# A change to a kernel

A Trainium2 kernel in raw Bass. Each change is traced through the code before it is run; then its result is given, and at the end why.

## The inputs

The reference program's inputs, by name, type and shape:

~~~text
r_bottom_mlp_out: float32 [2048, 128]
ids: int32 [2048, 27]
tbl_0: float32 [1000, 128]
tbl_1: float32 [12500, 128]
tbl_2: float32 [1000, 128]
tbl_3: float32 [1000, 128]
tbl_4: float32 [125000, 128]
tbl_5: float32 [1000, 128]
tbl_6: float32 [1250, 128]
tbl_7: float32 [1250, 128]
tbl_8: float32 [1000, 128]
tbl_9: float32 [1250, 128]
tbl_10: float32 [1000, 128]
tbl_11: float32 [12500, 128]
tbl_12: float32 [1000, 128]
tbl_13: float32 [12500, 128]
tbl_14: float32 [1000, 128]
tbl_15: float32 [1250, 128]
tbl_16: float32 [1250, 128]
tbl_17: float32 [1000, 128]
tbl_18: float32 [1000, 128]
tbl_19: float32 [12500, 128]
tbl_20: float32 [1250, 128]
tbl_21: float32 [1250, 128]
tbl_22: float32 [1250, 128]
tbl_23: float32 [12500, 128]
tbl_24: float32 [1000, 128]
tbl_25: float32 [1250, 128]
tbl_26: float32 [1000, 128]
W_top1: float32 [607, 512]
b_top1: float32 [512]
W_top2: float32 [512, 256]
b_top2: float32 [256]
W_top3: float32 [256, 1]
~~~

## The kernel

This version passes the check below.

~~~python
import concourse.bass as bass
from concourse import mybir
from contextlib import ExitStack
BATCH, FEATURES, D = 2048, 27, 128
SMALL_VOCAB = 1000
ONEHOT_TABLES = 8
BLOCK, HALF, TILE = 512, 256, 128
BLOCKS, TILES = BATCH // BLOCK, BLOCK // TILE
PAD = 32
GROUP = 4
JG = BLOCK // GROUP
PG = FEATURES - 1
PAIRS = FEATURES * PG // 2
CHUNK = PAIRS // 3
H1, H2 = 512, 256
HIGH, LOW = 0, 1
def slots(vocabs):
    onehot = [f for f in range(FEATURES) if vocabs[f] == SMALL_VOCAB][:ONEHOT_TABLES]
    gathered = [f for f in range(FEATURES) if f not in onehot]
    return gathered, onehot
def pair_rows(order):
    rows = []
    for g in range(PG):
        for f in range(g + 1, FEATURES):
            a, b = max(order[f], order[g]), min(order[f], order[g])
            rows.append(D + a * (a - 1) // 2 + b)
    return rows
def dlrm_tower(nc, bottom, ids, ids_onehot, tables, w_bottom_a, w_pairs, w_bottom_b, b1, w2, b2, w3, out):
    fp32, fp32r, i32 = mybir.dt.float32, mybir.dt.float32r, mybir.dt.int32
    ALU = mybir.AluOpType
    ACT = mybir.ActivationFunctionType
    gathered, onehot = slots([t.shape[0] for t in tables])
    NG, NO = len(gathered), len(onehot)
    VB = 8
    VP = SMALL_VOCAB // VB
    VP_A = VP // 16 * 16
    FQ = 4
    TQ = (NG + FQ - 1) // FQ
    RAWS = 5
    OP = NO // 2
    assert NO % 2 == 0 and VP <= 128
    def hot_use(half, p):
        return [("hot", half, p)]
    def tile_use(t):
        return [("tile", t, u) for u in range(TQ)]
    BUILD_ORDER = (hot_use(0, 0) + hot_use(0, 1) + tile_use(0) + hot_use(0, 2) + hot_use(0, 3) + tile_use(1)
                   + tile_use(2)[0:2] + hot_use(1, 0) + tile_use(2)[2:3] + hot_use(1, 1) + tile_use(2)[3:4]
                   + hot_use(1, 2) + tile_use(2)[4:5] + hot_use(1, 3) + tile_use(3))
    BUILDS = len(BUILD_ORDER)
    assert OP == 4 and TQ == 5 and BUILDS % 2 == 0
    def bank_slots(u):
        return range(u * FQ, min((u + 1) * FQ, NG))
    def nth(*use):
        return BUILD_ORDER.index(use)
    def tile_end(t):
        return nth("tile", t, TQ - 1) + 1
    def hot_end(half, p):
        return nth("hot", half, p) + 1
    HOTS = 2 * 2 * NO
    GB = 8
    GU = TILE // GROUP // GB
    GRAMS = TILES * GU
    GC = GROUP * PG
    RB = 4
    RG = (PG + RB - 1) // RB
    M1, M2 = H1 // 128, H2 // 128
    USE_R, USE_G, USE_X = 0, 1, 1 + RG
    USE_1 = USE_X + 3
    USE_2 = USE_1 + M1
    USE_Y = USE_2 + M2
    DENSE = USE_Y + 1
    reader = ["dve"] + ["dve" if u % 2 == 0 else "act" for u in range(RG)] + ["dve"] * 3 + ["dve"] * M1 + ["act"] * M2 + ["act"]
    HIGHS = 1 + 3 + M1
    assert DENSE % 2 == 0 and len(reader) == DENSE
    def read_by(engine, upto):
        return reader[:upto].count(engine)
    ctx = ExitStack()
    with ctx:
        def sb(name, shape, dt):
            return ctx.enter_context(nc.sbuf_tensor(name, shape, dt))
        def sem(name):
            return ctx.enter_context(nc.semaphore(name))
        KIB = 1024
        arena_at = (nc.sbuf_base + 31) // 32 * 32
        arena = sb("arena", [128, 20 * KIB // 4], fp32)
        weight_arena_at = (nc.sbuf_base + 31) // 32 * 32
        weight_arena = sb("weight_arena", [128, 12 * KIB // 4], fp32)
        def in_arena(name, shape, dt, at):
            return nc.alloc_sbuf_tensor_at(name, shape, dt, offset=arena_at + at)
        def in_weight_arena(name, shape, dt, at):
            return nc.alloc_sbuf_tensor_at(name, shape, dt, offset=weight_arena_at + at)
        raw = in_arena("raw", [128, RAWS, VB * D], fp32, 0)
        w1p_raw = in_weight_arena("w1p_raw", [CHUNK, 3, H1], fp32, 0)
        w1b_raw = in_weight_arena("w1b_raw", [128, H1], fp32, 6 * KIB)
        w2_raw = in_weight_arena("w2_raw", [128, M1, H2], fp32, 8 * KIB)
        pairT = in_weight_arena("pairT", [CHUNK, 2, 3, BLOCK], fp32r, 0)
        gram = in_arena("gram", [128, PG, JG], fp32, 0)
        h1 = in_arena("h1", [128, 2, M1, BLOCK], fp32r, 0)
        h2 = in_arena("h2", [128, M2, BLOCK], fp32, 16 * KIB)
        embT = sb("embT", [128, HALF, PAD], fp32)
        rows = sb("rows", [128, 2, NG * D], fp32)
        idx = sb("idx", [128, TILES, FEATURES], i32)
        table = sb("table", [128, NO, 2, VB * D], fp32r)
        id_raw = sb("id_raw", [128, 2, 2, HALF], i32)
        hot = sb("hot", [128, 2, 2, VB // 2, HALF], fp32r)
        vocab_i = sb("vocab_i", [128, VB], i32)
        vocab = sb("vocab", [128, VB], fp32)
        ident = sb("ident", [128, 128], fp32)
        packed = sb("packed", [128, GROUP, PAIRS], fp32)
        w1b_more = packed[:, 0:2, 0:H1 // 2]
        bot = sb("bot", [128, GROUP, D], fp32)
        botT = sb("botT", [128, 2, BLOCK], fp32r)
        w1p = sb("w1p", [CHUNK, 2, 3, H1], fp32r)
        w1b = sb("w1b", [128, 2, H1], fp32r)
        w2s = sb("w2s", [128, 2, M1, H2], fp32r)
        w3s = sb("w3s", [128, M2], fp32)
        b1s = sb("b1s", [128, M1], fp32)
        b2s = sb("b2s", [128, M2], fp32)
        y = sb("y", [128, GROUP], fp32)
        ps_build = [ctx.enter_context(nc.psum_tensor(f"ps_build{i}", [128, 512], fp32)) for i in range(2)]
        ps_gram = [ctx.enter_context(nc.psum_tensor(f"ps_gram{i}", [128, 1024], fp32)) for i in range(2)]
        ps_dense = [ctx.enter_context(nc.psum_tensor(f"ps_dense{i}", [128, 512], fp32)) for i in range(2)]
        consts_made = sem("consts_made")
        weights_in = sem("weights_in")
        idx_in = [sem(f"idx_in{t}") for t in range(TILES)]
        rows_in = [[sem(f"rows_in{s}_{u}") for u in range(TQ)] for s in range(2)]
        raw_in = [sem(f"raw_in{s}") for s in range(RAWS)]
        id_in = [sem(f"id_in{s}") for s in range(2)]
        bot_in = sem("bot_in")
        pad_set = sem("pad_set")
        table_high = sem("table_high")
        table_low = sem("table_low")
        w1b_added = sem("w1b_added")
        weights_high = sem("weights_high")
        weights_low = sem("weights_low")
        loads_begun = sem("loads_begun")
        gathers_begun = sem("gathers_begun")
        hot_made = sem("hot_made")
        hot_used = sem("hot_used")
        built = sem("built")
        emb_done = sem("emb_done")
        grammed = sem("grammed")
        gram_dve = sem("gram_dve")
        gram_act = sem("gram_act")
        densed = sem("densed")
        relu_done = sem("relu_done")
        high_made = sem("high_made")
        dense_dve = sem("dense_dve")
        dense_act = sem("dense_act")
        dve_step = sem("dve_step")
        out_done = sem("out_done")
        dense_read = {"dve": dense_dve, "act": dense_act}
        WEIGHT_LOADS = 7
        FIRST_STEPS = [(0, (0, 1), 0), (1, (0,), 1), (1, (1,), 2), (2, (0,), 3), (2, (1,), 4), (3, (0, 1), None)]
        def second_steps(half):
            return [(u, (0, 1), u - 1 if half == 0 and u in (1, 2) else None) for u in range(GU)]
        def gram_pieces(t, u, k):
            src = ps_gram[u % 2][PAD * k:PAD * (k + 1), :].rearrange("p (h c) -> p h c", h=2)
            src = src[:, :, 0:GB // 2 * GC].rearrange("p h (g c) -> p c h g", g=GB // 2)[:, k * PG:(k + 1) * PG]
            j = (t * GU + u) * GB
            dst = gram[PAD * k:PAD * (k + 1), :, j:j + GB].rearrange("p f (h g) -> p f h g", h=2)
            return dst, src
        def pack_pieces(u):
            for g in range(u * RB, min((u + 1) * RB, PG)):
                n = PG - g
                at = PAIRS - n * (n + 1) // 2
                src = ps_dense[(USE_G + u) % 2][:, (g % RB) * 128:(g % RB + 1) * 128]
                yield packed[:, :, at:at + n], src.rearrange("p (k f) -> p k f", k=GROUP)[:, :, g + 1:FEATURES]
        block = ctx.enter_context(nc.Block())
        @block.sync
        def _(sp):
            def load_idx(at, t):
                sp.dma_start(idx[:, t, :], ids[bass.ds(at, BLOCK), :][t * TILE:(t + 1) * TILE, :]).then_inc(idx_in[t], 16)
            def load_ids(at, n):
                half, p = n // OP, n % OP
                src = ids_onehot[2 * p:2 * p + 2, bass.ds(at, BLOCK)][:, half * HALF:(half + 1) * HALF]
                sp.dma_start(id_raw[:, n % 2, :, :], src.unsqueeze(0).broadcast_to([128, 2, HALF])).then_inc(id_in[n % 2], 16)
            def load_bottom(at):
                src = bottom[bass.ds(at, BLOCK), :].rearrange("(j k) d -> j k d", k=GROUP)
                sp.dma_start(bot[:, :, :], src).then_inc(bot_in, 16)
            def load_table(q):
                src = tables[onehot[q]].rearrange("(p v) d -> p (v d)", v=VB)
                sp.dma_start(raw[0:VP_A, q % RAWS, :], src[0:VP_A, :]).then_inc(raw_in[q % RAWS], 16)
                sp.dma_start(raw[VP_A:VP, q % RAWS, :], src[VP_A:VP, :]).then_inc(raw_in[q % RAWS], 16)
            def store(i, at):
                sp.wait_ge(dense_act, read_by("act", DENSE) * (i + 1))
                sp.sem_inc(loads_begun, 1)
                sp.dma_start(out[bass.ds(at, BLOCK), :].rearrange("(j k) o -> j (k o)", k=GROUP), y[:, :]).then_inc(out_done, 16)
            load_idx(0, 0)
            load_ids(0, 0)
            load_table(0)
            load_table(1)
            load_ids(0, 1)
            load_table(2)
            load_table(3)
            load_idx(0, 1)
            load_table(4)
            load_idx(0, 2)
            load_idx(0, 3)
            for q in range(RAWS, NO):
                sp.wait_ge(table_low, q - RAWS + 1)
                load_table(q)
            load_bottom(0)
            for n in range(2, 2 * OP):
                sp.wait_ge(hot_made, 4 * (n - 1))
                load_ids(0, n)
            with sp.Fori(1, BLOCKS) as i:
                at = sp.snap(i * BLOCK)
                before = sp.snap(i * BLOCK - BLOCK)
                def next_idx(t):
                    for u in range(TQ):
                        sp.wait_ge(rows_in[t % 2][u], 16 * len(bank_slots(u)) * (2 * i - 1 + t // 2))
                        sp.sem_inc(loads_begun, 1)
                    load_idx(at, t)
                def next_ids(n):
                    sp.wait_ge(hot_made, HOTS * i + 4 * (n - 1))
                    sp.sem_inc(loads_begun, 1)
                    load_ids(at, n)
                next_idx(0)
                next_idx(1)
                next_idx(2)
                next_ids(0)
                next_ids(1)
                next_idx(3)
                sp.wait_ge(densed, DENSE * (i - 1) + USE_R + 1)
                sp.sem_inc(loads_begun, 1)
                load_bottom(at)
                for n in range(2, OP + 1):
                    next_ids(n)
                store(i - 1, before)
                for n in range(OP + 1, 2 * OP):
                    next_ids(n)
            store(BLOCKS - 1, BATCH - BLOCK)
            sp.wait_ge(out_done, 16 * BLOCKS)
        @block.gpsimd
        def _(pool):
            nc.gpsimd.iota(vocab_i[:, :], pattern=[[1, VB]], base=0, channel_multiplier=VB).then_inc(consts_made, 1)
            nc.gpsimd.memset(ident[:, :], 0.0).then_inc(consts_made, 1)
            pool.wait_ge(consts_made, 2)
            nc.gpsimd.affine_select(out=ident[:, :], in_=ident[:, :], compare_op=ALU.not_equal, fill=1.0, base=0,
                                    pattern=[[-1, 128]], channel_multiplier=1).then_inc(consts_made, 1)
            def gather(i, t):
                pool.wait_ge(idx_in[t], 16 * (i + 1))
                for u in range(TQ):
                    if t >= 2:
                        pool.wait_ge(built, BUILDS * i + nth("tile", t - 2, u) + 1)
                    elif not (isinstance(i, int) and i == 0):
                        pool.wait_ge(built, BUILDS * (i - 1) + nth("tile", t + 2, u) + 1)
                    pool.sem_inc(gathers_begun, 1)
                    for s in bank_slots(u):
                        f = gathered[s]
                        nc.gpsimd.indirect_dma_start(
                            rows[:, t % 2, s * D:(s + 1) * D], None, tables[f],
                            bass.IndirectOffsetOnAxis(idx[:, t, f:f + 1], 0)).then_inc(rows_in[t % 2][u], 16)
            for t in range(TILES):
                gather(0, t)
            with pool.Fori(1, BLOCKS) as i:
                for t in range(TILES):
                    gather(i, t)
        @block.vector
        def _(dve):
            def low_part(dst, whole, high):
                return nc.vector.tensor_tensor(dst, whole, high.bitcast(fp32), ALU.subtract)
            def split_table(q):
                dve.wait_ge(table_high, q + 1)
                low_part(table[0:VP, q, LOW, :], raw[0:VP, q % RAWS, :], table[0:VP, q, HIGH, :]).then_inc(table_low, 1)
            def make_hot(i, half, p, parts=range(4)):
                n = half * OP + p
                first = isinstance(i, int) and i == 0
                if 0 in parts:
                    dve.wait_ge(id_in[n % 2], 16 * (OP * i + n // 2 + 1))
                for part in parts:
                    q, v0 = part // 2, part % 2
                    if n > 0 and part < 3:
                        dve.wait_ge(hot_used, 3 * (2 * OP * i + n - 1) + part + 1)
                    elif n > 0:
                        dve.wait_ge(built, BUILDS * i + hot_end((n - 1) // OP, (n - 1) % OP))
                    elif not first and part < 3:
                        dve.wait_ge(hot_used, 3 * (2 * OP * i - 1) + part + 1)
                    elif not first:
                        dve.wait_ge(built, BUILDS * (i - 1) + hot_end(1, OP - 1))
                    for v in range(VB // 2):
                        row = v0 * VB // 2 + v
                        last = nc.vector.tensor_scalar(hot[0:VP, q, v0, v, :], id_raw[0:VP, n % 2, q, :],
                                                       vocab[0:VP, row:row + 1], None, ALU.is_equal)
                    last.then_inc(hot_made, 1)
            def empty_gram(i, t, u):
                dve.wait_ge(grammed, GRAMS * i + t * GU + u + 1)
                for k in (0, 1):
                    last = nc.vector.tensor_copy(*gram_pieces(t, u, k))
                last.then_inc(gram_dve, 1)
            def pairs_of_half(i, half, next_hot):
                for n in range(2 * GU):
                    empty_gram(i, 2 * half + n // GU, n % GU)
                    if next_hot and n % 2:
                        make_hot(*next_hot, [n // 2])
            def dense_low(i, w, high_n, dst, high, rows_used=128):
                dve.wait_ge(high_made, HIGHS * i + high_n + 1)
                low_part(dst, ps_dense[w % 2][0:rows_used, :], high).then_inc(dense_dve, 1)
            def pack(i, u):
                dve.wait_ge(densed, DENSE * i + USE_G + u + 1)
                for dst, src in pack_pieces(u):
                    last = nc.vector.tensor_copy(dst, src)
                last.then_inc(dense_dve, 1)
            def dense(i, hots):
                dense_low(i, USE_R, 0, botT[:, LOW, :], botT[:, HIGH, :])
                for u in range(0, RG, 2):
                    pack(i, u)
                    hots(1, u // 2)
                for c in range(3):
                    dense_low(i, USE_X + c, 1 + c, pairT[:, LOW, c, :], pairT[:, HIGH, c, :], CHUNK)
                hots(2, 0)
                for m in range(M1):
                    if m < 3:
                        hots(2, m + 1)
                    dense_low(i, USE_1 + m, 4 + m, h1[:, LOW, m, :], h1[:, HIGH, m, :])
            def add_w1b():
                dve.wait_ge(weights_in, 16 * WEIGHT_LOADS)
                halves = w1b_raw[:, :].rearrange("p (a b) -> p a b", a=2)
                nc.vector.tensor_tensor(halves, halves, w1b_more, ALU.add).then_inc(w1b_added, 1)
            def split_weights():
                dve.wait_ge(weights_high, 3)
                low_part(w1p[:, LOW, :, :], w1p_raw[:, :, :], w1p[:, HIGH, :, :]).then_inc(weights_low, 1)
                low_part(w1b[:, LOW, :], w1b_raw[:, :], w1b[:, HIGH, :]).then_inc(weights_low, 1)
                low_part(w2s[:, LOW, :, :], w2_raw[:, :, :], w2s[:, HIGH, :, :]).then_inc(weights_low, 1)
            def block_work(i, more):
                if not (isinstance(i, int) and i == 0):
                    make_hot(i, 0, 3)
                pairs_of_half(i, 0, (i, 1, 0))
                for p in range(1, OP):
                    make_hot(i, 1, p)
                if isinstance(i, int) and i == 0:
                    add_w1b()
                    split_weights()
                pairs_of_half(i, 1, (i + 1, 0, 0) if more else None)
            nc.vector.memset(embT[:, :, FEATURES:PAD], 0.0).then_inc(pad_set, 1)
            dve.wait_ge(consts_made, 1)
            nc.vector.tensor_copy(vocab[:, :], vocab_i[:, :]).then_inc(dve_step, 1)
            dve.wait_ge(dve_step, 1)
            make_hot(0, 0, 0)
            split_table(0)
            split_table(1)
            for p in range(1, OP):
                make_hot(0, 0, p, [0])
                split_table(2 * p)
                make_hot(0, 0, p, [1])
                split_table(2 * p + 1)
                make_hot(0, 0, p, [2, 3])
            block_work(0, True)
            with dve.Fori(1, BLOCKS - 1) as i:
                dense(i - 1, lambda p, part: make_hot(i, 0, p, [part]))
                block_work(i, True)
            dense(BLOCKS - 2, lambda p, part: make_hot(BLOCKS - 1, 0, p, [part]))
            block_work(BLOCKS - 1, False)
            dense(BLOCKS - 1, lambda p, part: None)
        @block.scalar
        def _(act):
            def load_weights():
                for dst, src in ((w1b_raw[:, :], w_bottom_a), (w1b_more, w_bottom_b.rearrange("p (a b) -> p a b", a=2)),
                                 (w1p_raw[:, :, :], w_pairs.rearrange("(c p) h -> p c h", c=3)),
                                 (w2_raw[:, :, :], w2.rearrange("(c p) h -> p c h", p=128)),
                                 (w3s[:, :], w3), (b1s[:, :], b1), (b2s[:, :], b2)):
                    act.dma_start(dst, src).then_inc(weights_in, 16)
            def split_table(q):
                act.wait_ge(raw_in[q % RAWS], 32 * (q // RAWS + 1))
                nc.scalar.copy(table[0:VP, q, HIGH, :], raw[0:VP, q % RAWS, :]).then_inc(table_high, 1)
            def split_weights():
                act.wait_ge(weights_in, 16 * WEIGHT_LOADS)
                nc.scalar.copy(w1p[:, HIGH, :, :], w1p_raw[:, :, :]).then_inc(weights_high, 1)
                nc.scalar.copy(w2s[:, HIGH, :, :], w2_raw[:, :, :]).then_inc(weights_high, 1)
                act.wait_ge(w1b_added, 1)
                nc.scalar.copy(w1b[:, HIGH, :], w1b_raw[:, :]).then_inc(weights_high, 1)
            def emb_hot(i, half, p):
                s = nth("hot", half, p)
                act.wait_ge(built, BUILDS * i + s + 1)
                nc.scalar.copy(embT[:, :, NG + 2 * p:NG + 2 * p + 2],
                               ps_build[s % 2][:, :].rearrange("p (q b) -> p b q", q=2)).then_inc(emb_done, 1)
            def emb_tile(i, t, banks=range(TQ)):
                for u in banks:
                    s = nth("tile", t, u)
                    n = min(FQ, NG - u * FQ)
                    act.wait_ge(built, BUILDS * i + s + 1)
                    src = ps_build[s % 2][:, 0:n * 128].rearrange("p (f b) -> p b f", f=n)
                    b = t % 2 * TILE
                    nc.scalar.copy(embT[:, b:b + TILE, u * FQ:u * FQ + n], src).then_inc(emb_done, 1)
            def empty_gram(i, t, u):
                act.wait_ge(grammed, GRAMS * i + t * GU + u + 1)
                for k in (2, 3):
                    last = nc.scalar.copy(*gram_pieces(t, u, k))
                last.then_inc(gram_act, 1)
            def pairs_of_half(i, half):
                t = 2 * half
                for u, banks, lookups in FIRST_STEPS:
                    if 1 in banks:
                        empty_gram(i, t, u)
                    if lookups is not None:
                        emb_tile(i, t + 1, [lookups])
                for u, banks, lookups in second_steps(half):
                    empty_gram(i, t + 1, u)
                    if lookups is not None:
                        emb_tile(i, t + 2, [lookups])
            def dense_high(i, w, dst, rows_used=128):
                act.wait_ge(densed, DENSE * i + w + 1)
                nc.scalar.copy(dst, ps_dense[w % 2][0:rows_used, :]).then_inc(high_made, 1)
            def relayout(i):
                dense_high(i, USE_R, botT[:, HIGH, :])
                for u in range(RG):
                    if reader[USE_G + u] == "act":
                        act.wait_ge(densed, DENSE * i + USE_G + u + 1)
                        for dst, src in pack_pieces(u):
                            last = nc.scalar.copy(dst, src)
                        last.then_inc(dense_act, 1)
            def pair_highs(i):
                for c in range(3):
                    dense_high(i, USE_X + c, pairT[:, HIGH, c, :], CHUNK)
            def layer1(i, between=None):
                for m in range(M1):
                    if between is not None:
                        emb_tile(between, 0, [m])
                    w = USE_1 + m
                    act.wait_ge(densed, DENSE * i + w + 1)
                    nc.scalar.activation(ps_dense[w % 2][:, :], ps_dense[w % 2][:, :], ACT.Relu,
                                         bias=b1s[:, m:m + 1]).then_inc(relu_done, 1)
                    act.wait_ge(relu_done, M1 * i + m + 1)
                    nc.scalar.copy(h1[:, HIGH, m, :], ps_dense[w % 2][:, :]).then_inc(high_made, 1)
            def layer2(i, m):
                w = USE_2 + m
                act.wait_ge(densed, DENSE * i + w + 1)
                nc.scalar.activation(h2[:, m, :], ps_dense[w % 2][:, :], ACT.Relu,
                                     bias=b2s[:, m:m + 1]).then_inc(dense_act, 1)
            def layer3(i):
                act.wait_ge(densed, DENSE * i + USE_Y + 1)
                nc.scalar.copy(y[:, :], ps_dense[USE_Y % 2][:, 0:GROUP]).then_inc(dense_act, 1)
            def second_half(i):
                emb_hot(i, 1, 0)
                for p in range(1, OP):
                    emb_tile(i, 2, [p + 1])
                    if isinstance(i, int) and p == 2:
                        split_weights()
                    emb_hot(i, 1, p)
                pairs_of_half(i, 1)
            for q in range(NO):
                split_table(q)
                if q == 3:
                    emb_hot(0, 0, 0)
                if q == 5:
                    emb_hot(0, 0, 1)
            load_weights()
            emb_tile(0, 0)
            emb_hot(0, 0, 2)
            emb_hot(0, 0, 3)
            pairs_of_half(0, 0)
            second_half(0)
            with act.Fori(1, BLOCKS) as i:
                relayout(i - 1)
                emb_hot(i, 0, 0)
                pair_highs(i - 1)
                emb_hot(i, 0, 1)
                layer1(i - 1, i)
                emb_tile(i, 0, [4])
                layer2(i - 1, 0)
                emb_hot(i, 0, 2)
                emb_hot(i, 0, 3)
                layer2(i - 1, 1)
                layer3(i - 1)
                pairs_of_half(i, 0)
                second_half(i)
                act.wait_ge(out_done, 16 * i)
            relayout(BLOCKS - 1)
            pair_highs(BLOCKS - 1)
            layer1(BLOCKS - 1)
            layer2(BLOCKS - 1, 0)
            layer2(BLOCKS - 1, 1)
            layer3(BLOCKS - 1)
        @block.tensor
        def _(pe):
            def build_bank(i, s):
                if s >= 2:
                    pe.wait_ge(emb_done, BUILDS * i + s - 1)
                elif not (isinstance(i, int) and i == 0):
                    pe.wait_ge(emb_done, BUILDS * i)
                return ps_build[s % 2]
            def dense_bank(i, w):
                if w >= 2:
                    e = reader[w - 2]
                    pe.wait_ge(dense_read[e], read_by(e, DENSE) * i + read_by(e, w - 1))
                return ps_dense[w % 2]
            def onehot_pair(i, half, p, parts=range(4)):
                n = half * OP + p
                s = nth("hot", half, p)
                bank = build_bank(i, s) if 0 in parts else ps_build[s % 2]
                for part in parts:
                    q, v0 = part // 2, part % 2
                    if isinstance(i, int) and i == 0 and half == 0 and v0 == 0:
                        pe.wait_ge(table_low, 2 * p + q + 1)
                    pe.wait_ge(hot_made, HOTS * i + 4 * n + part + 1)
                    for v in range(VB // 2):
                        row = (v0 * VB // 2 + v) * D
                        for bits in (HIGH, LOW):
                            last = nc.tensor.matmul(bank[:, q * HALF:(q + 1) * HALF],
                                                    table[0:VP, 2 * p + q, bits, row:row + D],
                                                    hot[0:VP, q, v0, v, :], start=(v0 == v == bits == 0),
                                                    stop=(v0 == 1 and v == VB // 2 - 1 and bits == LOW))
                    last.then_inc(hot_used if part < 3 else built, 1)
            def transpose_tile(i, t, banks=range(TQ)):
                for u in banks:
                    pe.wait_ge(rows_in[t % 2][u], 16 * len(bank_slots(u)) * (2 * i + t // 2 + 1))
                    bank = build_bank(i, nth("tile", t, u))
                    for f, s in enumerate(bank_slots(u)):
                        last = nc.tensor.transpose(bank[:, f * 128:(f + 1) * 128], rows[:, t % 2, s * D:(s + 1) * D],
                                                   ident[:, :])
                    last.then_inc(built, 1)
            def pair_products(i, t, u, banks):
                v = t * GU + u
                if 0 in banks:
                    if u == 0:
                        pe.wait_ge(emb_done, BUILDS * i + max(tile_end(t), hot_end(t // 2, OP - 1)))
                    if v >= 2:
                        pe.wait_ge(gram_dve, GRAMS * i + v - 1)
                        pe.wait_ge(gram_act, GRAMS * i + v - 1)
                for b in banks:
                    for g in range(GB // 2):
                        at = t % 2 * TILE + (u * GB + b * GB // 2 + g) * GROUP
                        c = b * 512 + g * GC
                        last = nc.tensor.matmul(ps_gram[u % 2][:, c:c + GC],
                                                embT[:, at:at + GROUP, :].rearrange("p k f -> p (k f)"),
                                                embT[:, at:at + GROUP, 0:PG], start=True, stop=True)
                if 1 in banks:
                    last.then_inc(grammed, 1)
            def bottom_back(i):
                pe.wait_ge(bot_in, 16 * (i + 1))
                bank = dense_bank(i, USE_R)
                for k in range(GROUP):
                    last = nc.tensor.transpose(bank[:, k * JG:(k + 1) * JG], bot[:, k, :], ident[:, :])
                last.then_inc(densed, 1)
            def relayout(i, banks):
                if 0 in banks:
                    pe.wait_ge(gram_dve, GRAMS * (i + 1))
                    pe.wait_ge(gram_act, GRAMS * (i + 1))
                for u in banks:
                    bank = dense_bank(i, USE_G + u)
                    for g in range(u * RB, min((u + 1) * RB, PG)):
                        last = nc.tensor.transpose(bank[:, (g % RB) * 128:(g % RB + 1) * 128], gram[:, g, :], ident[:, :])
                    last.then_inc(densed, 1)
            def wait_dense(i, upto):
                for e in ("dve", "act"):
                    pe.wait_ge(dense_read[e], read_by(e, DENSE) * i + read_by(e, upto))
            def pairs_back(i, chunks):
                if 0 in chunks:
                    wait_dense(i, USE_X)
                for c in chunks:
                    bank = dense_bank(i, USE_X + c)
                    for k in range(GROUP):
                        last = nc.tensor.transpose(bank[0:CHUNK, k * JG:(k + 1) * JG],
                                                   packed[:, k, c * CHUNK:(c + 1) * CHUNK], ident[:, :])
                    last.then_inc(densed, 1)
            def split_product(bank, w, x, first=False, end=False):
                for m, (a, b) in enumerate(((HIGH, HIGH), (HIGH, LOW), (LOW, HIGH))):
                    last = nc.tensor.matmul(bank[:, :], w(a), x(b), start=(first and m == 0), stop=(end and m == 2))
                return last
            def layer1(i, between=None):
                for m in range(M1):
                    if between is not None:
                        transpose_tile(between, 0, [m])
                    bank = dense_bank(i, USE_1 + m)
                    cols = slice(m * 128, (m + 1) * 128)
                    if m == 0:
                        wait_dense(i, USE_G)
                    split_product(bank, lambda a: w1b[:, a, cols], lambda b: botT[:, b, :], first=True)
                    if m == 0:
                        wait_dense(i, USE_1)
                    for c in range(3):
                        last = split_product(bank, lambda a: w1p[:, a, c, cols], lambda b: pairT[:, b, c, :], end=(c == 2))
                    last.then_inc(densed, 1)
            def layer2(i, m, chunks=range(M1)):
                w = USE_2 + m
                bank = dense_bank(i, w) if 0 in chunks else ps_dense[w % 2]
                cols = slice(m * 128, (m + 1) * 128)
                for c in chunks:
                    if m == 0:
                        wait_dense(i, USE_1 + c + 1)
                    last = split_product(bank, lambda a: w2s[:, a, c, cols], lambda b: h1[:, b, c, :],
                                         first=(c == 0), end=(c == M1 - 1))
                if M1 - 1 in chunks:
                    last.then_inc(densed, 1)
            def layer3(i):
                wait_dense(i, USE_Y)
                bank = dense_bank(i, USE_Y)
                for k in range(GROUP):
                    for c in range(M2):
                        last = nc.tensor.matmul(bank[:, k:k + 1], h2[:, c, k * JG:(k + 1) * JG], w3s[:, c:c + 1],
                                                start=(c == 0), stop=(c == M2 - 1))
                last.then_inc(densed, 1)
            def pairs_of_half(i, half):
                t = 2 * half
                for u, banks, lookups in FIRST_STEPS:
                    pair_products(i, t, u, banks)
                    if lookups is not None:
                        transpose_tile(i, t + 1, [lookups])
                for u, banks, lookups in second_steps(half):
                    pair_products(i, t + 1, u, banks)
                    if lookups is not None:
                        transpose_tile(i, t + 2, [lookups])
            def second_half(i):
                onehot_pair(i, 1, 0)
                for p in range(1, OP):
                    transpose_tile(i, 2, [p + 1])
                    onehot_pair(i, 1, p)
                pairs_of_half(i, 1)
            pe.wait_ge(consts_made, 3)
            onehot_pair(0, 0, 0)
            onehot_pair(0, 0, 1)
            transpose_tile(0, 0)
            onehot_pair(0, 0, 2)
            onehot_pair(0, 0, 3)
            pe.wait_ge(pad_set, 1)
            pairs_of_half(0, 0)
            second_half(0)
            pe.wait_ge(weights_low, 3)
            with pe.Fori(1, BLOCKS) as i:
                onehot_pair(i, 0, 0, [0])
                bottom_back(i - 1)
                relayout(i - 1, [0])
                onehot_pair(i, 0, 0, [1])
                relayout(i - 1, [1, 2])
                onehot_pair(i, 0, 0, [2])
                relayout(i - 1, [3, 4])
                onehot_pair(i, 0, 0, [3])
                relayout(i - 1, [5, 6])
                onehot_pair(i, 0, 1, [0])
                pairs_back(i - 1, [0, 1])
                onehot_pair(i, 0, 1, [1])
                pairs_back(i - 1, [2])
                onehot_pair(i, 0, 1, [2, 3])
                layer1(i - 1, i)
                layer2(i - 1, 0, [0, 1, 2])
                transpose_tile(i, 0, [4])
                layer2(i - 1, 0, [3])
                onehot_pair(i, 0, 2)
                onehot_pair(i, 0, 3)
                layer2(i - 1, 1)
                layer3(i - 1)
                pairs_of_half(i, 0)
                second_half(i)
                pe.wait_ge(dense_act, read_by("act", DENSE) * i)
            bottom_back(BLOCKS - 1)
            relayout(BLOCKS - 1, range(RG))
            pairs_back(BLOCKS - 1, range(3))
            layer1(BLOCKS - 1)
            layer2(BLOCKS - 1, 0)
            layer2(BLOCKS - 1, 1)
            layer3(BLOCKS - 1)
def kernel(**inputs):
    import numpy as _np
    import concourse.bacc as _bacc
    from concourse import mybir as _mybir
    from concourse.bass_utils import run_bass_kernel_spmd as _run
    nc = _bacc.Bacc("TRN2", target_bir_lowering=False, num_devices=1)
    tables = [_np.asarray(inputs[f"tbl_{f}"]) for f in range(FEATURES)]
    ids = _np.asarray(inputs["ids"])
    w1 = _np.asarray(inputs["W_top1"])
    gathered, onehot = slots([t.shape[0] for t in tables])
    layouts = {
        "bottom": _np.asarray(inputs["r_bottom_mlp_out"]),
        "ids": ids,
        "ids_onehot": ids[:, onehot].T,
        "w_bottom_a": w1[0:D],
        "w_pairs": w1[pair_rows(gathered + onehot)],
        "w_bottom_b": w1[D + PAIRS:],
        "b1": _np.asarray(inputs["b_top1"]).reshape(H1 // 128, 128).T,
        "w2": _np.asarray(inputs["W_top2"]),
        "b2": _np.asarray(inputs["b_top2"]).reshape(H2 // 128, 128).T,
        "w3": _np.asarray(inputs["W_top3"]).reshape(H2 // 128, 128).T,
    }
    arrays, args = {}, {}
    def operand(name, a):
        a = _np.ascontiguousarray(a)
        arrays[name + "_dram"] = a
        return nc.dram_tensor(name + "_dram", a.shape, _mybir.dt.from_np(a.dtype), kind="ExternalInput").ap()
    for name, a in layouts.items():
        args[name] = operand(name, a)
    args["tables"] = [operand(f"tbl_{f}", t) for f, t in enumerate(tables)]
    args["out"] = nc.dram_tensor("y_dram", (BATCH, 1), _mybir.dt.float32, kind="ExternalOutput").ap()
    dlrm_tower(nc, **args)
    r = _run(nc, [arrays], core_ids=[0])
    return r.results[0]["y_dram"]
~~~

## The check

Each version is built for the chip and then run in the instruction-level simulator with its race detector on. The run must end, and the outputs must be finite and agree with the reference within bounds. A version can fail by a data race, a semaphore race, a deadlock, NaN or inf, wrong values, a read of memory that it has not written, or a refusal by the build. The simulator fills memory that was never written with NaN and refuses most reads of bytes that still belong to an earlier tile.

## Change 1, to the kernel above

~~~diff
--- before.py
+++ after.py
@@ -20,8 +20,8 @@
     return gathered, onehot
 def pair_rows(order):
     rows = []
-    for g in range(PG):
-        for f in range(g + 1, FEATURES):
+    for f in range(1, FEATURES):
+        for g in range(f):
             a, b = max(order[f], order[g]), min(order[f], order[g])
             rows.append(D + a * (a - 1) // 2 + b)
     return rows
@@ -39,15 +39,19 @@
     RAWS = 5
     OP = NO // 2
     assert NO % 2 == 0 and VP <= 128
-    def hot_use(half, p):
-        return [("hot", half, p)]
-    def tile_use(t):
-        return [("tile", t, u) for u in range(TQ)]
-    BUILD_ORDER = (hot_use(0, 0) + hot_use(0, 1) + tile_use(0) + hot_use(0, 2) + hot_use(0, 3) + tile_use(1)
-                   + tile_use(2)[0:2] + hot_use(1, 0) + tile_use(2)[2:3] + hot_use(1, 1) + tile_use(2)[3:4]
-                   + hot_use(1, 2) + tile_use(2)[4:5] + hot_use(1, 3) + tile_use(3))
+    def hot_use(half, p, bank):
+        return [(("hot", half, p), bank)]
+    def tile_use(t, first_bank):
+        return [(("tile", t, u), (first_bank + u) % 2) for u in range(TQ)]
+    first, inner = tile_use(2, 0)[:2], [(use, (1 - b)) for use, b in tile_use(2, 0)[2:]]
+    build_plan = (hot_use(0, 0, 0) + hot_use(0, 1, 1) + tile_use(0, 0) + hot_use(0, 2, 1) + hot_use(0, 3, 0)
+                  + tile_use(1, 1) + first
+                  + inner[0:1] + hot_use(1, 0, 0) + inner[1:2] + hot_use(1, 1, 1) + inner[2:3] + hot_use(1, 2, 0)
+                  + hot_use(1, 3, 1) + tile_use(3, 0))
+    BUILD_ORDER = [use for use, _ in build_plan]
+    BUILD_BANK = [bank for _, bank in build_plan]
     BUILDS = len(BUILD_ORDER)
-    assert OP == 4 and TQ == 5 and BUILDS % 2 == 0
+    assert OP == 4 and TQ == 5
     def bank_slots(u):
         return range(u * FQ, min((u + 1) * FQ, NG))
     def nth(*use):
@@ -61,6 +65,7 @@
     GU = TILE // GROUP // GB
     GRAMS = TILES * GU
     GC = GROUP * PG
+    GR = (GROUP - 1) * PAD + PG
     RB = 4
     RG = (PG + RB - 1) // RB
     M1, M2 = H1 // 128, H2 // 128
@@ -94,7 +99,7 @@
         w1b_raw = in_weight_arena("w1b_raw", [128, H1], fp32, 6 * KIB)
         w2_raw = in_weight_arena("w2_raw", [128, M1, H2], fp32, 8 * KIB)
         pairT = in_weight_arena("pairT", [CHUNK, 2, 3, BLOCK], fp32r, 0)
-        gram = in_arena("gram", [128, PG, JG], fp32, 0)
+        gram = in_arena("gram", [GR, PG, JG], fp32, 0)
         h1 = in_arena("h1", [128, 2, M1, BLOCK], fp32r, 0)
         h2 = in_arena("h2", [128, M2, BLOCK], fp32, 16 * KIB)
         embT = sb("embT", [128, HALF, PAD], fp32)
@@ -155,17 +160,18 @@
         def second_steps(half):
             return [(u, (0, 1), u - 1 if half == 0 and u in (1, 2) else None) for u in range(GU)]
         def gram_pieces(t, u, k):
-            src = ps_gram[u % 2][PAD * k:PAD * (k + 1), :].rearrange("p (h c) -> p h c", h=2)
+            rows_k = slice(PAD * k, min(PAD * (k + 1), GR))
+            src = ps_gram[u % 2][rows_k, :].rearrange("p (h c) -> p h c", h=2)
             src = src[:, :, 0:GB // 2 * GC].rearrange("p h (g c) -> p c h g", g=GB // 2)[:, k * PG:(k + 1) * PG]
             j = (t * GU + u) * GB
-            dst = gram[PAD * k:PAD * (k + 1), :, j:j + GB].rearrange("p f (h g) -> p f h g", h=2)
+            dst = gram[rows_k, :, j:j + GB].rearrange("p f (h g) -> p f h g", h=2)
             return dst, src
         def pack_pieces(u):
-            for g in range(u * RB, min((u + 1) * RB, PG)):
-                n = PG - g
-                at = PAIRS - n * (n + 1) // 2
-                src = ps_dense[(USE_G + u) % 2][:, (g % RB) * 128:(g % RB + 1) * 128]
-                yield packed[:, :, at:at + n], src.rearrange("p (k f) -> p k f", k=GROUP)[:, :, g + 1:FEATURES]
+            for n in range(u * RB, min((u + 1) * RB, PG)):
+                f = n + 1
+                at = f * (f - 1) // 2
+                src = ps_dense[(USE_G + u) % 2][:, (n % RB) * 128:(n % RB + 1) * 128]
+                yield packed[:, :, at:at + f], src.rearrange("p (k g) -> p k g", k=GROUP)[:, :, 0:f]
         block = ctx.enter_context(nc.Block())
         @block.sync
         def _(sp):
@@ -303,7 +309,6 @@
                     last = nc.vector.tensor_copy(dst, src)
                 last.then_inc(dense_dve, 1)
             def dense(i, hots):
-                dense_low(i, USE_R, 0, botT[:, LOW, :], botT[:, HIGH, :])
                 for u in range(0, RG, 2):
                     pack(i, u)
                     hots(1, u // 2)
@@ -332,6 +337,7 @@
                 if isinstance(i, int) and i == 0:
                     add_w1b()
                     split_weights()
+                dense_low(i, USE_R, 0, botT[:, LOW, :], botT[:, HIGH, :])
                 pairs_of_half(i, 1, (i + 1, 0, 0) if more else None)
             nc.vector.memset(embT[:, :, FEATURES:PAD], 0.0).then_inc(pad_set, 1)
             dve.wait_ge(consts_made, 1)
@@ -374,13 +380,13 @@
                 s = nth("hot", half, p)
                 act.wait_ge(built, BUILDS * i + s + 1)
                 nc.scalar.copy(embT[:, :, NG + 2 * p:NG + 2 * p + 2],
-                               ps_build[s % 2][:, :].rearrange("p (q b) -> p b q", q=2)).then_inc(emb_done, 1)
+                               ps_build[BUILD_BANK[s]][:, :].rearrange("p (q b) -> p b q", q=2)).then_inc(emb_done, 1)
             def emb_tile(i, t, banks=range(TQ)):
                 for u in banks:
                     s = nth("tile", t, u)
                     n = min(FQ, NG - u * FQ)
                     act.wait_ge(built, BUILDS * i + s + 1)
-                    src = ps_build[s % 2][:, 0:n * 128].rearrange("p (f b) -> p b f", f=n)
+                    src = ps_build[BUILD_BANK[s]][:, 0:n * 128].rearrange("p (f b) -> p b f", f=n)
                     b = t % 2 * TILE
                     nc.scalar.copy(embT[:, b:b + TILE, u * FQ:u * FQ + n], src).then_inc(emb_done, 1)
             def empty_gram(i, t, u):
@@ -388,13 +394,15 @@
                 for k in (2, 3):
                     last = nc.scalar.copy(*gram_pieces(t, u, k))
                 last.then_inc(gram_act, 1)
-            def pairs_of_half(i, half):
+            def pairs_of_half(i, half, dense=None):
                 t = 2 * half
                 for u, banks, lookups in FIRST_STEPS:
                     if 1 in banks:
                         empty_gram(i, t, u)
                     if lookups is not None:
                         emb_tile(i, t + 1, [lookups])
+                    if u == 0 and dense is not None:
+                        layer3(dense)
                 for u, banks, lookups in second_steps(half):
                     empty_gram(i, t + 1, u)
                     if lookups is not None:
@@ -403,7 +411,6 @@
                 act.wait_ge(densed, DENSE * i + w + 1)
                 nc.scalar.copy(dst, ps_dense[w % 2][0:rows_used, :]).then_inc(high_made, 1)
             def relayout(i):
-                dense_high(i, USE_R, botT[:, HIGH, :])
                 for u in range(RG):
                     if reader[USE_G + u] == "act":
                         act.wait_ge(densed, DENSE * i + USE_G + u + 1)
@@ -432,12 +439,13 @@
                 act.wait_ge(densed, DENSE * i + USE_Y + 1)
                 nc.scalar.copy(y[:, :], ps_dense[USE_Y % 2][:, 0:GROUP]).then_inc(dense_act, 1)
             def second_half(i):
-                emb_hot(i, 1, 0)
-                for p in range(1, OP):
-                    emb_tile(i, 2, [p + 1])
-                    if isinstance(i, int) and p == 2:
+                for p in range(OP - 1):
+                    emb_tile(i, 2, [p + 2])
+                    emb_hot(i, 1, p)
+                    if isinstance(i, int) and p == 1:
                         split_weights()
-                    emb_hot(i, 1, p)
+                emb_hot(i, 1, OP - 1)
+                dense_high(i, USE_R, botT[:, HIGH, :])
                 pairs_of_half(i, 1)
             for q in range(NO):
                 split_table(q)
@@ -462,8 +470,7 @@
                 emb_hot(i, 0, 2)
                 emb_hot(i, 0, 3)
                 layer2(i - 1, 1)
-                layer3(i - 1)
-                pairs_of_half(i, 0)
+                pairs_of_half(i, 0, i - 1)
                 second_half(i)
                 act.wait_ge(out_done, 16 * i)
             relayout(BLOCKS - 1)
@@ -475,11 +482,13 @@
         @block.tensor
         def _(pe):
             def build_bank(i, s):
-                if s >= 2:
-                    pe.wait_ge(emb_done, BUILDS * i + s - 1)
+                before = [n for n in range(s) if BUILD_BANK[n] == BUILD_BANK[s]]
+                if before:
+                    pe.wait_ge(emb_done, BUILDS * i + before[-1] + 1)
                 elif not (isinstance(i, int) and i == 0):
-                    pe.wait_ge(emb_done, BUILDS * i)
-                return ps_build[s % 2]
+                    last = max(n for n in range(BUILDS) if BUILD_BANK[n] == BUILD_BANK[s])
+                    pe.wait_ge(emb_done, BUILDS * (i - 1) + last + 1)
+                return ps_build[BUILD_BANK[s]]
             def dense_bank(i, w):
                 if w >= 2:
                     e = reader[w - 2]
@@ -488,7 +497,7 @@
             def onehot_pair(i, half, p, parts=range(4)):
                 n = half * OP + p
                 s = nth("hot", half, p)
-                bank = build_bank(i, s) if 0 in parts else ps_build[s % 2]
+                bank = build_bank(i, s) if 0 in parts else ps_build[BUILD_BANK[s]]
                 for part in parts:
                     q, v0 = part // 2, part % 2
                     if isinstance(i, int) and i == 0 and half == 0 and v0 == 0:
@@ -522,9 +531,9 @@
                     for g in range(GB // 2):
                         at = t % 2 * TILE + (u * GB + b * GB // 2 + g) * GROUP
                         c = b * 512 + g * GC
-                        last = nc.tensor.matmul(ps_gram[u % 2][:, c:c + GC],
-                                                embT[:, at:at + GROUP, :].rearrange("p k f -> p (k f)"),
-                                                embT[:, at:at + GROUP, 0:PG], start=True, stop=True)
+                        last = nc.tensor.matmul(ps_gram[u % 2][0:GR, c:c + GC],
+                                                embT[:, at:at + GROUP, :].rearrange("p k g -> p (k g)")[:, 0:GR],
+                                                embT[:, at:at + GROUP, 1:FEATURES], start=True, stop=True)
                 if 1 in banks:
                     last.then_inc(grammed, 1)
             def bottom_back(i):
@@ -539,8 +548,9 @@
                     pe.wait_ge(gram_act, GRAMS * (i + 1))
                 for u in banks:
                     bank = dense_bank(i, USE_G + u)
-                    for g in range(u * RB, min((u + 1) * RB, PG)):
-                        last = nc.tensor.transpose(bank[:, (g % RB) * 128:(g % RB + 1) * 128], gram[:, g, :], ident[:, :])
+                    for n in range(u * RB, min((u + 1) * RB, PG)):
+                        last = nc.tensor.transpose(bank[:, (n % RB) * 128:(n % RB) * 128 + GR], gram[0:GR, n, :],
+                                                   ident[0:GR, 0:GR])
                     last.then_inc(densed, 1)
             def wait_dense(i, upto):
                 for e in ("dve", "act"):
@@ -591,21 +601,27 @@
                         last = nc.tensor.matmul(bank[:, k:k + 1], h2[:, c, k * JG:(k + 1) * JG], w3s[:, c:c + 1],
                                                 start=(c == 0), stop=(c == M2 - 1))
                 last.then_inc(densed, 1)
-            def pairs_of_half(i, half):
+            def pairs_of_half(i, half, dense=None):
                 t = 2 * half
                 for u, banks, lookups in FIRST_STEPS:
                     pair_products(i, t, u, banks)
                     if lookups is not None:
                         transpose_tile(i, t + 1, [lookups])
+                    if u == 0 and dense is not None:
+                        layer3(dense)
                 for u, banks, lookups in second_steps(half):
                     pair_products(i, t + 1, u, banks)
                     if lookups is not None:
                         transpose_tile(i, t + 2, [lookups])
             def second_half(i):
-                onehot_pair(i, 1, 0)
-                for p in range(1, OP):
-                    transpose_tile(i, 2, [p + 1])
-                    onehot_pair(i, 1, p)
+                for p in range(OP - 1):
+                    onehot_pair(i, 1, p, [0, 1])
+                    transpose_tile(i, 2, [p + 2])
+                    onehot_pair(i, 1, p, [2, 3])
+                onehot_pair(i, 1, OP - 1)
+                if not isinstance(i, int):
+                    pe.wait_ge(dense_act, read_by("act", DENSE) * i)
+                bottom_back(i)
                 pairs_of_half(i, 1)
             pe.wait_ge(consts_made, 3)
             onehot_pair(0, 0, 0)
@@ -619,7 +635,6 @@
             pe.wait_ge(weights_low, 3)
             with pe.Fori(1, BLOCKS) as i:
                 onehot_pair(i, 0, 0, [0])
-                bottom_back(i - 1)
                 relayout(i - 1, [0])
                 onehot_pair(i, 0, 0, [1])
                 relayout(i - 1, [1, 2])
@@ -639,11 +654,8 @@
                 onehot_pair(i, 0, 2)
                 onehot_pair(i, 0, 3)
                 layer2(i - 1, 1)
-                layer3(i - 1)
-                pairs_of_half(i, 0)
+                pairs_of_half(i, 0, i - 1)
                 second_half(i)
-                pe.wait_ge(dense_act, read_by("act", DENSE) * i)
-            bottom_back(BLOCKS - 1)
             relayout(BLOCKS - 1, range(RG))
             pairs_back(BLOCKS - 1, range(3))
             layer1(BLOCKS - 1)
~~~

### Trace

**Step 1, the hunks in order.**
- `pair_rows`: pairs listed f outer, g inner; changes the `w_pairs` row order.
- `build_plan`: each use carries a bank in `BUILD_BANK`; tile 2's banks 2..4 now precede hot (1,0..2).
- `GR` = 3*32+26 = 122; `gram` gets 122 partitions; `gram_pieces` clips its rows.
- `pack_pieces`: at = f(f-1)/2, width f, columns 0:f.
- DVE: the USE_R `dense_low` moves into `block_work`, before the second half.
- ACT: `BUILD_BANK` indexing; `layer3` moves into `pairs_of_half`; `dense_high(USE_R)` moves into `second_half`, before `pairs_of_half`; the weight split follows hot (1,1).
- PE: `build_bank` waits, Gram operands, 122-row transposes, `layer3` placement, split one-hot pairs, `bottom_back` and the `dense_act` wait moved.

**Step 2, the bank plan by hand.** With NG=19 and TQ=5, the indices (bank) are: 0 hot00(0), 1 hot01(1), 2-6 tile0(0,1,0,1,0), 7 hot02(1), 8 hot03(0), 9-13 tile1(1,0,1,0,1), 14 t2u0(0), 15 t2u1(1), 16 t2u2(1), 17 hot10(0), 18 t2u3(0), 19 hot11(1), 20 t2u4(1), 21 hot12(0), 22 hot13(1), 23-27 tile3(0,1,0,1,0). BUILDS = 28. Tuples are unique, so `nth` is well defined.

**Step 3, is the count on `built` in index order?** PE runs hot10 parts 0,1, then t2u2, then hot10 parts 2,3. The increment is `last.then_inc(hot_used if part < 3 else built, 1)`, so t2u2 posts 17 and hot10 posts 18, matching indices 16 and 17. Likewise 18/19 and 20/21, then 22. ACT empties t2u2, hot10, t2u3, hot11, t2u4, hot12, hot13: the same order, so `emb_done` counts agree.

**Step 4, can a bank be overwritten before it is read?** hot10 is opened first on bank 0: the latest earlier bank-0 use is 14, wait 28i+15. t2u2 on bank 1: predecessor 15, wait 16. hot11 on bank 1: predecessor 16, wait 17. t2u3 on bank 0: predecessor 17, wait 18, posted after hot10 has completed. hot12: predecessor 18, wait 19; t2u4: 19, wait 20; hot13: 20, wait 21; tile3 u0: 21, wait 22. At block start, hot00 needs 28(i-1)+28 (last bank-0 use is 27) and hot01 needs 28(i-1)+27. Each wait names exactly the reader that must be finished. No PE write meets an ACT read in one bank.

**Step 5, does interleaving break accumulation?** Parts 0,1 finish the q=0 group; parts 2,3 start q=1 with `start`. The transposes between them go to the other bank. The PSUM page of the Trainium skill says a first matmul clears written bits over its own bank only, and q=0 is already closed when q=1 clears the bank. Sums survive.

**Step 6, does block 0 deadlock at the weight split?** ACT blocks on `w1b_added` after hot11, with `emb_done` at 20. DVE reaches `add_w1b` after `make_hot(0,1,3)`, which needs hot12's `hot_used` and `built` 22. PE's hot12 needs 19 and t2u4 needs 20, both posted. hot12 therefore completes, DVE adds, ACT resumes. hot13 needs 21, which comes after the split. No cycle.

**Step 7, Gram values and shapes.** The stationary operand is 122 columns of the flattened 4x32; the moving one is `embT[:, at:at+GROUP, 1:FEATURES]`, 4x26 = 104 = GC columns. Output is 122 partitions by 104, each 4-group half at b*512, inside one bank. Row 32k+g, column k*26+n holds e_g·e_(n+1). `gram_pieces` for k=3 takes rows 96:122 on both sides, 26 rows; the others take 32. Slots 27..31 are zeroed by the `memset` awaited through `pad_set`.

**Step 8, transpose and pack.** `gram[0:GR, n, :]` is 122x128 and the identity 122x122, giving 128x122 in the slot of 128 columns. Columns 122..127 are not written by this transpose: are they read? The pack takes k*32+g with g<f<=26; the greatest is 96+25 = 121. Not read. Offsets run f=1 at 0, f=2 at 1, f=26 at 325, ending at 351 = PAIRS. `pair_rows` emits f outer, g<f inner, so f=2's rows are 1 and 2, the same layout; max/min removes orientation. Values match.

**Step 9, moved `bottom_back`.** DENSE is 18, with 12 DVE and 6 ACT readers. `layer3(i-1)` posts `densed` 18i, then `bottom_back(i)` posts 18i+1; the order is kept. Bank 0 was last used by w=16, read by ACT; `pe.wait_ge(dense_act, read_by("act", DENSE) * i)` stands directly before it. Block 0 is the first use. The next `relayout` (w=1, bank 1) has no wait in `dense_bank`, but that same 6i wait covered USE_Y's reader. w=2 then waits for `dense_dve` 12i+1, which follows both the ACT and DVE reads of bank 0.

**Step 10, counts and `botT`.** `high_made` reaches 8i before USE_R's copy, then 8i+1; DVE waits `HIGHS * i + 0 + 1`. DVE's 12 reads of block i-1 precede it in program order. Overwriting `botT`: ACT waits `densed` 18i+1, posted by PE after `layer1(i-1)`; the tensor page states matmuls complete in program order. `layer1(i)` waits 12i+1 through `wait_dense(i, USE_G)`. `bot` is reloaded only after `densed` 18(i-1)+1, and `bottom_back` waits `bot_in` 16(i+1). The last block runs it inside the loop at i=3, so the removed trailing call is not missed.

**Step 11, `layer3` after the first Gram step.** `gram` occupies 26*128*4 = 13 KiB; `h2` starts at 16 KiB, so early Gram evacuation does not touch `h2`. `h1` (0..16 KiB) is overlapped, but its last reader `layer2(i-1, 1)` precedes the first `pair_products`, whose `grammed` gates the copies. PE and ACT both place `layer3` after the u=0 step's lookup; that step occurs once. `y` is overwritten only after `out_done` 16i.

**Step 12, can SP's store stall the others?** `store(i-1)` waits `dense_act` 6i while ids 5..7 are unissued. PE's `layer3` needs tile 0 and hot (0,0..3), ids 0..3; DVE's interleaved `make_hot(i,1,0)` needs id 4. All are issued before the store. No cycle. Gather waits use `nth`, and tile uses still finish in order.

**Step 13, weighing.** No fault was met. The riskiest new access is the pack read beside the unwritten columns 122..127, closed by `[:, :, 0:f]`; next is bank 0 under `bottom_back`, closed by the `dense_act` wait ahead of it. The version is expected to pass, the remaining risk being a builder rule not printed for the 122-row transpose.

Verdict before the run: it passes the check (chance of passing: 91 in 100).

### Result

The version passed the check.

## Why change 1 passed

A near version deadlocked:

~~~text
DeadlockException: Deadlock detected!
simulate(): machine quiescent with 26 timeline(s) still parked — deadlock:
  core 0 I-1085: parked on SemWait { wait: SyncWait { sync_type: semaphore, id: 141, ant_name: Some("high_made"), wait_mode: sem_ge_imm, wait_value: Some(1), wait_reg: None }, receive_overhead_ns: 7 }
  core 0 I-1936: parked on SemWait { wait: SyncWait { sync_type: semaphore, id: 127, ant_name: Some("w1b_added"), wait_mode: sem_ge_imm, wait_value: Some(1), wait_reg: None }, receive_overhead_ns: 8 }
[cut]
~~~

From that version to this one:

~~~diff
--- before.py
+++ after.py
@@ -335,8 +335,8 @@
                 for p in range(1, OP):
                     make_hot(i, 1, p)
-                dense_low(i, USE_R, 0, botT[:, LOW, :], botT[:, HIGH, :])
                 if isinstance(i, int) and i == 0:
                     add_w1b()
                     split_weights()
+                dense_low(i, USE_R, 0, botT[:, LOW, :], botT[:, HIGH, :])
                 pairs_of_half(i, 1, (i + 1, 0, 0) if more else None)
             nc.vector.memset(embT[:, :, FEATURES:PAD], 0.0).then_inc(pad_set, 1)
~~~

The tightest point is block 0, where DVE and ACT each wait on the other. ACT's `second_half` runs `split_weights()` after `emb_hot(i, 1, p)` with p = 1. It stops at `act.wait_ge(w1b_added, 1)`, well before `dense_high(i, USE_R, botT[:, HIGH, :])`, which posts the first `high_made`. On DVE, `add_w1b()` posts `w1b_added`, and `dense_low(i, USE_R, 0, ...)` waits for `high_made` 1. The version holds because `dense_low` stands after `add_w1b()` and `split_weights()`. `add_w1b()` needs only `weights_in`, once `make_hot(0, 1, 3)` is done; that needs `built` 22, which PE reaches with `emb_done` 20, already posted by ACT.

In the near version `dense_low` comes first. DVE then waits for `high_made` while ACT waits for `w1b_added`, and each post lies behind the other's wait. The message shows both: I-1085 parked on `high_made` with value 1 (likely DVE's `dense_low`) and I-1936 on `w1b_added` with value 1 (likely ACT's `split_weights`). It names no engine.

The rule comes from the code: an engine's queue runs in order, and a post behind a blocked wait never occurs. The PSUM page states that the ScalarE and VectorE queues are strict FIFO. On a chip: not run.

The trace in hindsight. The forecast was right. Step 6 decided it: it places ACT's stop on `w1b_added` after hot11 with `emb_done` at 20, and shows DVE reaching `add_w1b` once `built` is 22. The recount agrees: hot12 is index 21 and needs 19, t2u4 needs 20, hot13 needs 21. Step 6 leaves unsaid that `dense_low` stands behind `add_w1b()`, and step 10 counts `high_made` without joining the two. The near version turns on that order. The 28 builds, 12 and 6 readers, 18 uses, 122 rows, 13 KiB and pack offsets also recount. Step 13's doubt about a builder rule for the 122-row transpose is settled for this checker, not for a chip.

To carry over. When a wait moves between two in-order queues that also exchange one-time setup signals, list each engine's posts and waits for the first block in program order, and check that no post sits behind a wait that the other engine's blocked queue must satisfy.
